# A change to a kernel

A Trainium2 kernel in raw Bass. Each change is traced through the code before it is run; then its result is given, and at the end why.

## The inputs

From the reference program:

~~~python
kernel_name = 'mk_recurrent_d1_jaxref_r2_0768df'
_drawn_inputs = setup_inputs
def setup_inputs(seed: int=0):
    np.random.seed(seed)
    _w = jnp.asarray
    def _L0_attn_setup():
        import jax, jax.numpy as jnp
        import numpy as np
        B, T, D, R = (8, 1024, 1024, 4)
        key = jax.random.key(seed)
        ks = jax.random.split(key, 9)
        u = jax.random.normal(ks[0], (B, T, D), dtype=jnp.float32)
        a = 3.0 + 0.2 * jax.random.uniform(ks[1], (D,), dtype=jnp.float32)
        b = 0.02 * jax.random.normal(ks[2], (D,), dtype=jnp.float32)
        c = 0.02 * jax.random.normal(ks[3], (D,), dtype=jnp.float32)
        d = 0.02 * jax.random.normal(ks[4], (D,), dtype=jnp.float32)
        gate_w = jax.random.normal(ks[5], (D, D), dtype=jnp.float32) / np.float32(np.sqrt(D))
        gate_b = jnp.zeros((D,), dtype=jnp.float32)
        d_lr_u = 0.02 * jax.random.normal(ks[6], (D, R), dtype=jnp.float32)
        d_lr_v = 0.02 * jax.random.normal(ks[7], (R, D), dtype=jnp.float32)
        return {'u': u, 'a': a, 'b': b, 'c': c, 'd': d, 'gate_w': gate_w, 'gate_b': gate_b, 'd_lr_u': d_lr_u, 'd_lr_v': d_lr_v}
    _L0_attn_in = _L0_attn_setup()
    def _L0_ffn_setup():
        import jax, jax.numpy as jnp
        import numpy as np
        TOP_K = 2
        key = jax.random.key(seed)
        ks = jax.random.split(key, 5)
        B, S, D, INTER, E = (4, 1024, 1024, 1024, 8)
        x = jax.random.normal(ks[0], (B, S, D), dtype=jnp.float32)
        w1 = jax.random.normal(ks[1], (INTER, D), dtype=jnp.float32) * (1.0 / np.sqrt(D))
        w3 = jax.random.normal(ks[2], (INTER, INTER), dtype=jnp.float32) * (1.0 / np.sqrt(INTER))
        w2 = jax.random.normal(ks[3], (D, INTER), dtype=jnp.float32) * (1.0 / np.sqrt(INTER))
        wr = jax.random.normal(ks[4], (E, D), dtype=jnp.float32) * (1.0 / np.sqrt(D))
        return {'x': x, 'w1': w1, 'w3': w3, 'w2': w2, 'wr': wr}
    _L0_ffn_in = _L0_ffn_setup()
    _d = {'L0_attn_u': _L0_attn_in['u'], 'L0_attn_a': _L0_attn_in['a'], 'L0_attn_b': _L0_attn_in['b'], 'L0_attn_c': _L0_attn_in['c'], 'L0_attn_d': _L0_attn_in['d'], 'L0_attn_gate_w': _L0_attn_in['gate_w'], 'L0_attn_gate_b': _L0_attn_in['gate_b'], 'L0_attn_d_lr_u': _L0_attn_in['d_lr_u'], 'L0_attn_d_lr_v': _L0_attn_in['d_lr_v'], 'L0_ffn_w1': _L0_ffn_in['w1'], 'L0_ffn_w3': _L0_ffn_in['w3'], 'L0_ffn_w2': _L0_ffn_in['w2'], 'L0_ffn_wr': _L0_ffn_in['wr']}
    _x0 = _d['L0_attn_u']
    _d['L0_attn_u'] = jax.random.normal(jax.random.fold_in(jax.random.key(seed), 1), (4, 1024, 1024), dtype=_x0.dtype)
    del _x0
    return _d
def setup_inputs(seed=0):
    import zlib
    import numpy as np
    out = dict(_drawn_inputs(seed))
    spreads = {'L0_attn_gate_b': (0.0, 0.8)}
    factors = {'L0_attn_a': 8.0,
     'L0_attn_b': 8.0,
     'L0_attn_c': 8.0,
     'L0_attn_gate_w': 4.385,
     'L0_attn_d_lr_u': 8.0,
     'L0_attn_d_lr_v': 8.0,
     'L0_ffn_w1': 7.842,
     'L0_ffn_w3': 2.955,
     'L0_ffn_wr': 8.0}
    for name, (base, spread) in spreads.items():
        noise = np.random.default_rng([zlib.crc32(name.encode()), seed]).standard_normal(out[name].shape)
        drawn = base * np.exp(spread * noise) if base else spread * noise
        out[name] = jnp.asarray(drawn.astype(out[name].dtype))
    for name, factor in factors.items():
        out[name] = (out[name] * factor).astype(out[name].dtype)
    return out
~~~

## The kernel

This version passes the check below. Parts that the changes do not touch are left out, as marked.

~~~python
from contextlib import ExitStack
import concourse.bass as bass
from concourse import mybir
P = 128
D = 1024
KT = D // P
TOK = 4096
SEQ = 1024
UT = 1024
HT = 512
E = 8
RANK = 4
EPS = 1e-5
Q = 32
NQ = P // Q
QC = D // NQ
NU = 4
GATE = 4
# ... lines 19 to 21 left out
RAW = 2
SOURCE = {L2: 2, L2 + 1: 3, L2 + 2: 0, L2 + 3: 1}
FOLDED = tuple(n for n in SOURCE if SOURCE[n] < RAW)
JOBS = [(u, r) for u in (2, 3, 0, 1) for r in range(KT)] + [("wr", 0)]
JOBS += [("w1", r) for r in range(KT)]
PLACES = 9
BANKS = 5
# ... lines 29 to 34 stand in the diff
CA, CB, CC, CD, CG, CU, CV, CW, CN = 0, 8, 16, 24, 32, 40, 72, 104, 360
CHAINS = ((0, 1), (2,), (3, 4), (5, 6))
# ... lines 37 to 39 left out
BLK = {"a": (0, 0), "c": (1, 0), "b": (0, 1), "d": (1, 1)}
# ... lines 41 to 69 left out
        self.eng = eng
        self.seen = {}
    def wait_ge(self, sem, value):
        if value > self.seen.get(id(sem), 0):
            self.seen[id(sem)] = value
            self.eng.wait_ge(sem, value)
def counts(*names):
    return {name: k + 1 for k, name in enumerate(names)}
# ... lines 78 to 97 left out
HI = counts(*((0, i) for i in (2, 4, 5, 6)), *((n, i) for n in range(1, NN) for i in range(7)))
LO = HI
TS = counts(*((0, k) for k in (2, 4, 1)), *((n, k) for n in range(1, NN) for k in (1, 2, 4, 3)))
SS = counts(*((0, k) for k in (1, 2, 4)), *((w, k) for w in (1, 2) for k in (1, 3, 2, 4)))
WH = counts(*((0, p) for p in (4, 2, 5, 6)), *((1, p) for p in range(5)), (2, 0), (1, 5), (2, 1), (1, 6),
            *((2, p) for p in range(2, 7)))
WO = counts(*((0, p) for p in (2, 4, 5, 6)), *((w, p) for w in (1, 2) for p in range(7)))
# ... lines 105 to 110 stand in the diff
BACK = (counts(*range(RAW, GATE)), counts(*range(RAW, GATE), *((n, h) for n in FOLDED for h in range(2))))
PIECES = {"a": 4, "c": 2}
PART = counts(*((b, k) for b in "ac" for k in range(PIECES[b])))
HALVES = (slice(0, 2), slice(2, 4))
def program(nc, x, xT, xa, wB, w11, w1, wr, w2T, small, out):
    loads, loaded = {}, [0] * PLACES
    for n in range(NN):
        for b in "acbd" if n else "bd":
# ... lines 119 to 125 left out
    for n in range(NN):
        for c, chain in enumerate(chains(n)):
            for j in range(4):
                b = (4 * (4 * n + c + (n > 0)) + j) % BANKS
                for i in chain:
                    bank[(n, i, j)] = b
                    before_in_bank[(n, i, j)] = held[b]
# ... lines 133 to 138 stand in the diff
    pr_d = nc.dram_tensor("pr_d", (P, RANK), F32).ap()
    with ExitStack() as ctx:
        def sb(name, shape, dt=F32):
            return ctx.enter_context(nc.sbuf_tensor(name, shape, dt))
        def ps(name, shape):
            return ctx.enter_context(nc.psum_tensor(name, shape, F32))
        def sem(name):
            return ctx.enter_context(nc.semaphore(name))
        def both(name):
            with nc.sbuf_tensor(name + "f", [P, 4, HT], F32) as f:
                pass
# ... lines 150 to 156 stand in the diff
                with nc.sbuf_tensor("tail", [P, 4, HT], F32) as tail:
                    pass
            X.append(both(f"x{q}"))
        s1 = sb("s1", [P, 4, HT])
        u3 = sb("u3", [P, 4, HT])
        rows = sb("rows", [P, 2, D])
        bcs = [sb(f"bc{h}", [P, 2, HT]) for h in range(2)]
        cst = sb("cst", [P, CN])
        L = sb("L", [P, TOK // P, E])
        lg = sb("lg", [P, KT * Q])
        mhalf = sb("mhalf", [P, 4])
        iota = sb("iota", [P, E])
        mvu = sb("mvu", [P, 2 * NU, Q])
        nm = sb("nm", [P, 1])
        acs = sb("acs", [P, 2 * NU, 2, 4])
        ws = sb("ws", [P, KT])
        wrs = sb("wrs", [P, 1])
        sw = sb("sw", [P, E])
        hb = sb("hb", [P, KT])
        aa = sb("aa", [P, KT])
# ... lines 177 to 182 stand in the diff
        y = sb("y", [P, KT, Q])
        mvs = sb("mvs", [P, Q])
        def w_f(p, part):
            return W[p][part][0][:, :, :]
        def w_r(p, part):
            return W[p][part][1][:, :, :]
        def w_from(w, p):
            return {0: w_f(2, 1), 1: w_f(6, 1), 2: w_f(6, 0)}.get(p, w_f(p, 1)) if w == 0 else w_f(p, 1)
        def piece(buf, c0, m, n):
            return buf[:, c0:c0 + m * n].rearrange("p (m n) -> p m n", n=n)
        Pz = bcs[0][:, :, :].rearrange("p a n -> p (a n)").rearrange("p (t q) -> p t q", q=Q)
# ... lines 194 to 204 left out
        wr32 = cst[:, CW:CW + KT * Q].rearrange("p (k e) -> p k e", e=Q)
# ... lines 206 to 211 left out
        lgp = [ps(f"lgp{i}", [P, HT]) for i in range(2)]
# ... lines 213 to 217 left out
        s_cst = sem("s_cst")
        s_po = sem("s_po")
        s_pz = sem("s_pz")
        s_xs = [sem(f"s_xs{b}") for b in "acbd"]
# ... lines 222 to 234 left out
        s_td = sem("s_td")
        s_hq = sem("s_hq")
# ... lines 237 to 242 stand in the diff
        s_s = sem("s_s")
        s_sws = sem("s_sws")
# ... lines 245 to 247 left out
        s_mm = sem("s_mm")
# ... lines 249 to 258 left out
        s_lq = sem("s_lq")
        s_rt = sem("s_rt")
# ... lines 261 to 297 left out
        def xf(n, name):
            return X[PLACE[n][name][0]][0][:, :, :]
        def xr(n, name):
            return X[PLACE[n][name][0]][1][:, :, :]
        def in_group(v, q):
            return v.rearrange("p (j q i) -> p q j i", q=NQ, i=Q)[:, q, :, :]
        def done(g):
            return 4 * (g + 1)
        def vacated(on, n, name):
# ... lines 307 to 313 left out
            elif was == "T1":
                on.wait_ge(s_t, TS[(0, 1)])
                on.wait_ge(s_lq, LQ[(0, "b")])
# ... lines 317 to 319 left out
            else:
                on.wait_ge(s_mm, done(was))
        def raw_in(on, n, b):
            if n == 0 and b in "ac":
                for s in s_x0[b]:
                    on.wait_ge(s, 16)
            elif RAW <= n < GATE:
                on.wait_ge(s_ln, LN[(n, b)])
            elif n in FOLDED:
                on.wait_ge(s_fs, FOLD[(n, b)])
            else:
                loaded_in(on, n, b)
# ... lines 332 to 336 left out
        def w_in(on, w, i):
# ... lines 338 to 342 left out
            else:
                on.wait_ge(s_wo, WO[(w, i)])
        def part_in(on, b, k):
            on.wait_ge(s_xo0, PART[(b, k)])
# ... lines 347 to 352 stand in the diff
            return 8 * n + 4 * i + j + 1
        def sl(n, i, j):
            return 12 * (n - RAW) + 4 * (i - 4) + j + 1
        def c_buf(n, i, j):
            if i == 1 and n >= L2:
                return xf(n, "p")[:, j, :]
# ... lines 359 to 362 left out
            return xf(n, "o")[:, j, :] if n < L2 else xt[:, j, :]
# ... lines 364 to 415 left out
        def _(eng):
            on = Waits(eng)
            def row(q):
                if q >= 2:
                    job_done(on, q - 2)
                of, r = JOBS[q]
# ... lines 422 to 428 left out
                eng.dma_start(job_buf(q)[0:E, :] if of == "wr" else job_buf(q), src).then_inc(s_row[q % 2], 16)
            def sums_out():
                job_done(on, JOBS.index(("wr", 0)))
                eng.dma_start(sw_d, wrs[0:E, :]).then_inc(s_sws, 16)
# ... lines 433 to 435 left out
            def first_block(b, k):
                src = xa[k] if b == "a" else part(xT[BATCH[0], 1, 0], b, k)
                eng.dma_start(part(xf(0, b), b, k), src).then_inc(s_x0[b][k], 16)
            def first_weights(b, k):
                eng.dma_start(part(w_from(0, 1), b, k), part(wB[0, 0, 1], b, k)).then_inc(s_w0[b][k], 16)
            def weights(w, p, o, k):
                if w:
                    on.wait_ge(s_mm, done(7 * ((GATE, L2)[w - 1] - 1) + p))
                eng.dma_start(w_f(p, 1), wB[w, o - 1, k - 1]).then_inc(s_wl[p], 16)
            def load(n, b):
                kh, h = BLK[b]
# ... lines 447 to 449 left out
                elif n == GATE:
                    on.wait_ge(s_xs["acbd".index(b)], 16)
# ... lines 452 to 457 left out
                eng.dma_start(xf(n, b), src).then_inc(s_pl[loads[(n, b)][0]], 16)
            def save(b):
                raw_in(on, RAW, b)
                kh, h = BLK[b]
                eng.dma_start(xh_d[kh, h], xf(RAW, b)).then_inc(s_xs["acbd".index(b)], 16)
            def stats_out(s):
                on.wait_ge(s_mvs, MV[s])
                to = mv_d[s].rearrange("r (t q i) -> q (r t) i", q=NQ, i=Q)
                for q in range(NQ):
                    eng.dma_start(to[q], mvs[Q * q:Q * q + 8, :]).then_inc(s_mvd, 16)
            def stats_back(n, h):
                s = 2 * n + h if n < GATE else 2 * SOURCE[n] + h
                on.wait_ge(s_mvd, 16 * NQ * MV[s])
# ... lines 471 to 488 left out
            def keep_back(k):
                n, i = KEPT[k]
                o, h = OUT_OF[i]
                on.wait_ge(s_mm, done(HOME[k][3]))
# ... lines 493 to 498 stand in the diff
            def parts_back():
                on.wait_ge(s_ps, 16)
                eng.dma_start(bcs[1][:, 1, :], pr_d.rearrange("p r -> (p r)").partition_broadcast(P)).then_inc(s_at, 16)
            def copy(s):
                r0, r1 = max(E, s * P), (s + 1) * P
# ... lines 504 to 512 left out
            eng.dma_start(cst[:, :], small).then_inc(s_cst, 16)
# ... lines 514 to 516 left out
            for t in range(4, len(TILES)):
# ... lines 518 to 568 left out
                        row(q)
                if (n, p, j) in turned_at:
# ... lines 571 to 576 stand in the diff
                    sums_back()
                if (n, p, j) in save_at:
# ... lines 579 to 583 left out
                if n == NN - 1:
                    if at == (4, 0):
# ... lines 586 to 588 left out
                        for q in range(NQ):
                            eng.dma_start(x8[rows8[q], :], x[0:E, q * QC:(q + 1) * QC]).then_inc(s_x8, 16)
                    if at == (2, 0):
                        on.wait_ge(s_mm, done(7 * (NN - 1) + 1))
# ... lines 593 to 595 left out
                    if at == (4, 1):
                        on.wait_ge(s_oz, 1)
                        on.wait_ge(s_yt, 1)
                        for q in range(NQ):
                            for g in range(NQ):
                                eng.dma_start(y8[rows8[q], :].rearrange("e (k c) -> e k c", c=P)[:, :, Q * g:Q * (g + 1)],
# ... lines 602 to 605 left out
            for q in range(NQ - 1):
                eng.dma_start(out[0:E, q * QC:(q + 1) * QC], fin[rows8[q], :]).then_inc(s_out, 16)
            on.wait_ge(s_cp, 16 * (TOK // P))
            on.wait_ge(s_out, 16 * NQ)
        @block.gpsimd
        def _(eng):
            on = Waits(eng)
            eng.memset(mhalf[:, :], -0.5).then_inc(s_po, 1)
# ... lines 614 to 619 stand in the diff
                ins.then_inc(s_po, 1)
                on.wait_ge(s_po, count[0])
            def deviations(s):
                job_done(on, 4 * MV[s] - 1)
                eng.tensor_scalar(mvu[:, s, 0:4], acs[:, s, 0, :], 1.0 / D, None, ALU.mult)
                link(eng.tensor_scalar(mvu[:, s, 4:8], acs[:, s, 1, :], 1.0 / D, EPS, ALU.mult, ALU.add))
# ... lines 626 to 630 left out
            eng.memset(y[:, :, E:Q], 0.0).then_inc(s_y, 1)
            on.wait_ge(s_mm, done(TAIL_AFTER))
            eng.memset(tb[:, 0:D + QC], 0.0).then_inc(s_oz, 1)
        @block.scalar
        def _(eng):
            on = Waits(eng)
            count = [0]
            def link(ins):
                count[0] += 1
                ins.then_inc(s_ac, 1)
                on.wait_ge(s_ac, count[0])
# ... lines 642 to 645 left out
            def row_sums(q):
                job_loaded(on, q)
                of, r = JOBS[q]
                buf = job_buf(q)
                if of == "w1":
                    eng.activation(buf, buf, ACT.Copy, accum_out=ws[:, r:r + 1]).then_inc(s_st2, 1)
                    return
                if of == "wr":
                    eng.activation(buf[0:E, :], buf[0:E, :], ACT.Copy, accum_out=wrs[0:E, :]).then_inc(s_st2, 1)
# ... lines 655 to 659 left out
            def first_block(b, k):
                on.wait_ge(s_x0[b][k], 16)
                eng.activation(part(xr(0, "h" + "01"[b == "c"]), b, k), part(xf(0, b), b, k), ACT.Copy).then_inc(s_xh0, 1)
            def first_weights(b, k):
                p = "ac".index(b)
                on.wait_ge(s_w0[b][k], 16)
                if (b, k) == ("a", 0):
                    eng.activation(w_r(0, 0)[:, 0, 2 * P:HT], w_from(0, 0)[:, 0, 2 * P:HT], ACT.Copy).then_inc(s_wh0, 1)
                    return
                eng.activation(part(w_r(p, 0), b, k), part(w_from(0, p), b, k), ACT.Copy).then_inc(s_wh0, 1)
            def high3(e):
                vacated(on, 0, "h3")
# ... lines 672 to 677 stand in the diff
                eng.activation(w_r(3, 0)[:, of, :], w_f(3, 1)[:, of, :], ACT.Copy).then_inc(s_wq, 1)
            def activated(n, b):
                on.wait_ge(s_fd, FOLD[(n, b)])
                eng.activation(xf(n, b), xf(n, b), ACT.Silu, scale=-1.0).then_inc(s_fs, 1)
            def high(n, i):
                vacated(on, n, f"h{i}")
                if i in (0, 1, 6):
                    raw_in(on, n, x_from(n, i))
                else:
                    on.wait_ge(s_t, TS[(n, {2: 2, 3: 3, 4: 4, 5: 1}[i])])
                eng.activation(xr(n, f"h{i}"), xf(n, x_from(n, i)), ACT.Copy).then_inc(s_hi, 1)
            def weights(w, p):
# ... lines 690 to 693 left out
                if (w, p) == (0, 6):
                    on.wait_ge(s_wo, WO[(0, 2)])
                eng.activation(w_r(p, 0), w_from(w, p), ACT.Copy).then_inc(s_wh, 1)
            def evict(n, i, j):
                bk = main[bank[(n, i, j)]][:, :]
                if i == 0:
                    on.wait_ge(s_mm, mm(n, i, j))
                    if n:
                        c_gone(on, n - 1, 6, j)
                    eng.activation(s1[:, j, :], bk, ACT.Copy).then_inc(s_pa, 1)
                elif (n, i) == (0, 3):
                    on.wait_ge(s_mm, mm(n, i, j))
                    c_gone(on, 0, 1, j)
                    eng.activation(u3[:, j, :], bk, ACT.Copy).then_inc(s_p3, 1)
                elif i == 1:
                    on.wait_ge(s_mm, mm(n, i, j))
# ... lines 710 to 713 left out
                    if n == GATE:
                        on.wait_ge(s_hb, 1)
                        eng.activation(c_buf(n, i, j), bk, ACT.Tanh, bias=hb[:, j:j + 1], scale=0.5).then_inc(s_pa, 1)
                    elif n < RAW:
                        eng.activation(c_buf(n, i, j), bk, ACT.Copy).then_inc(s_pa, 1)
                    else:
                        eng.activation(c_buf(n, i, j), bk, ACT.Silu).then_inc(s_pa, 1)
                elif i in OUT_OF and n >= RAW:
                    on.wait_ge(s_pv, pv(n, i, j))
                    c, o = c_buf(n, i, j), OUT_OF[i][0]
                    if n == GATE:
                        on.wait_ge(s_hb, 1)
                        eng.activation(c, c, ACT.Tanh, bias=hb[:, 4 * o + j:4 * o + j + 1], scale=0.5).then_inc(s_sl, 1)
# ... lines 727 to 751 left out
            for t in range(4, len(TILES)):
# ... lines 753 to 757 left out
                if n == 0:
# ... lines 759 to 774 left out
                    if at == (6, 2):
                        high(1, 1)
# ... lines 777 to 782 stand in the diff
                    if at == (0, 0):
                        activated(n, "b")
# ... lines 785 to 788 left out
                if at == (0, 0) and n == GATE:
                    on.wait_ge(s_cst, 16)
                    eng.activation(hb[:, :], cst[:, CG:CG + KT], ACT.Copy, scale=0.5).then_inc(s_hb, 1)
                    eng.activation(aa[:, :], cst[:, CA:CA + KT], ACT.Tanh).then_inc(s_hb, 1)
                if at == (1, 0) and n == GATE:
                    on.wait_ge(s_dl, 1)
                    eng.activation(th, dl, ACT.Tanh, scale=0.5).then_inc(s_th, 1)
# ... lines 796 to 838 left out
            eng.dma_start(out[0:E, q * QC:(q + 1) * QC], fin[rows8[q], :]).then_inc(s_out, 16)
        @block.tensor
        def _(eng):
# ... lines 842 to 850 left out
            def first_product(k):
                xh, xl = xr(0, "h0"), xr(0, "l0")
                wh, wl = w_r(0, 0), w_r(0, 1)
                out_of = [main[bank[(0, 0, j)]][:, :] for j in range(4)]
                js = [slice(j * P, (j + 1) * P) for j in range(4)]
                if k == 3:
                    part_in(on, "a", k)
                    for j in range(4):
                        three(out_of[j], wh[:, k, js[j]], wl[:, k, js[j]], xh[:, k, :], xl[:, k, :], False,
                              False).then_inc(s_mm, 1)
# ... lines 861 to 877 left out
            def second_product(k):
                xh, xl = xr(0, "h1"), xr(0, "l1")
                wh, wl = w_r(1, 0), w_r(1, 1)
                part_in(on, "c", k * PIECES["c"] // 4)
                for j in range(4):
                    bank_free(on, 0, 1, j)
                    js = slice(j * P, (j + 1) * P)
                    ins = three(main[bank[(0, 1, j)]][:, :], wh[:, k, js], wl[:, k, js], xh[:, k, :], xl[:, k, :],
                                False, k == 3)
                    if k == 3:
                        ins.then_inc(s_mm, 1)
            def product(n, i, j):
# ... lines 890 to 893 left out
                    w_in(on, w, i)
                    x_in(on, n, i)
# ... lines 896 to 901 stand in the diff
                        on.wait_ge(s_wz, k // 2 + 1)
                        on.wait_ge(s_lz, k // 2 + 1)
                    first, last = begins and k == 0, ends and k == 3
                    if n < L2:
                        ins = three(o, wh[:, k, js], wl[:, k, js], xh[:, k, :], xl[:, k, :], first, last)
                    else:
                        ins = three(o, xh[:, k, js], xl[:, k, js], wh[:, k, :], wl[:, k, :], first, last)
                ins.then_inc(s_mm, 1)
            def logits(n, b):
                kh, h = BLK[b]
                on.wait_ge(s_cst, 16)
                raw_in(on, n, b)
                if n and kh == 0:
                    on.wait_ge(s_rt, 2 * n + h - 1)
                for k in range(4):
                    for q in range(NQ):
# ... lines 918 to 923 stand in the diff
                on.wait_ge(s_pz, 2)
                on.wait_ge(s_rt, 2 * NU)
# ... lines 926 to 928 left out
                for j in of:
# ... lines 930 to 934 left out
                    for q in range(NQ):
                        ins = eng.matmul(acc[o][Q * q:Q * (q + 1), 0:P].rearrange("p (k i) -> p k i", i=Q),
# ... lines 937 to 939 left out
            def last_product(o, e):
# ... lines 941 to 944 left out
                for k in range(4 * o, 4 * o + 4):
                    for q in range(NQ):
                        r = q * QC + P * e
                        ins = eng.matmul(made8[e][Q * q:Q * (q + 1), :], tb[:, Q * k:Q * (k + 1)], w2f[:, k, r:r + P],
                                         start=(k == 4), stop=(k == 3))
                return ins
# ... lines 951 to 955 left out
            for t in range(7, len(TILES)):
# ... lines 957 to 959 left out
                    product(*tile_of(t))
                if n == 0:
# ... lines 962 to 970 stand in the diff
                aggregate(NN - 1, i, range(4)).then_inc(s_ph, 1)
            for e in range(2):
# ... lines 973 to 976 left out
        def _(eng):
            on = Waits(eng)
            count = [0]
            def link(ins):
                count[0] += 1
                ins.then_inc(s_dv, 1)
                on.wait_ge(s_dv, count[0])
            def tt(o, a, b, op):
                return eng.tensor_tensor(o, a, b, op)
            def stats_turned(s):
                on.wait_ge(s_mv, MV[s])
                on.wait_ge(s_po, 3)
                if MV[s] > 1:
                    on.wait_ge(s_mvd, 16 * NQ * (MV[s] - 1))
                eng.transpose(mvs[:, :], mvu[:, s, :]).then_inc(s_mvs, 1)
            def first_block(b, k):
# ... lines 993 to 997 left out
                tt(part(xr(0, "l" + h), b, k), part(xf(0, b), b, k), part(xr(0, "h" + h), b, k).bitcast(F32),
                   ALU.subtract).then_inc(s_xo0, 1)
            def first_weights(b, k):
# ... lines 1001 to 1004 left out
                tt(part(w_r(p, 1), b, k), part(w_from(0, p), b, k), part(w_r(p, 0), b, k).bitcast(F32),
                   ALU.subtract).then_inc(s_wo0, 1)
            def difference(e):
                for b in "bd":
                    raw_in(on, 0, b)
                of = HALVES[e]
                tt(xf(0, "f")[:, of, :], xf(0, "d")[:, of, :], xf(0, "b")[:, of, :], ALU.subtract).then_inc(s_td, 1)
            def low3(e):
                on.wait_ge(s_hq, e + 1)
                vacated(on, 0, "l3")
                of = HALVES[e]
                tt(xr(0, "l3")[:, of, :], xf(0, "f")[:, of, :], xr(0, "h3")[:, of, :].bitcast(F32),
                   ALU.subtract).then_inc(s_lz, 1)
            def weights_difference(e):
# ... lines 1019 to 1021 left out
                of = HALVES[e]
                tt(w_f(3, 1)[:, of, :], w_f(2, 1)[:, of, :], w_f(5, 1)[:, of, :], ALU.subtract).then_inc(s_sd, 1)
            def low_weights3(e):
                on.wait_ge(s_wq, e + 1)
                of = HALVES[e]
                tt(w_r(3, 1)[:, of, :], w_f(3, 1)[:, of, :], w_r(3, 0)[:, of, :].bitcast(F32), ALU.subtract).then_inc(s_wz, 1)
            def normalize(n, b):
                h = BLK[b][1]
                loaded_in(on, n, b)
                on.wait_ge(s_bc[h], 16 * BACK[h][n])
# ... lines 1032 to 1037 stand in the diff
                loaded_in(on, n, b)
                on.wait_ge(s_bc[1], 16 * BACK[1][(n, h)])
                job_done(on, len(JOBS) - 1)
                mean, rstd = bcs[1][:, 0, :], bcs[1][:, 1, :].unsqueeze(1).to_broadcast([P, 4, HT])
                for j in range(4):
                    o = 4 * kh + j
                    ins = eng.scalar_tensor_tensor(v[:, j, :], mean, ws[:, o:o + 1], v[:, j, :], ALU.mult, ALU.subtract)
                link(ins)
                tt(v, v, rstd, ALU.mult).then_inc(s_fd, 1)
            def low(n, i):
                on.wait_ge(s_hi, HI[(n, i)])
                if i < 2:
                    vacated(on, n, f"l{i}")
                    raw_in(on, n, x_from(n, i))
# ... lines 1052 to 1054 left out
                elif i != 6:
                    on.wait_ge(s_t, TS[(n, {2: 4, 3: 3, 4: 4, 5: 1}[i])])
# ... lines 1057 to 1063 stand in the diff
            def x_sum(n, k):
                a, b, c, d = (xf(n, q) for q in "abcd")
                f = xf(n, "f")
                aside = 1 < n < GATE
                if (n, k) == (0, 2):
                    raw_in(on, 0, "a")
                    on.wait_ge(s_hq, 2)
                    on.wait_ge(s_lz, 2)
                    tt(f, f, a, ALU.add).then_inc(s_t, 1)
                elif k == 1:
                    raw_in(on, n, "a")
                    raw_in(on, n, "b")
# ... lines 1076 to 1079 left out
                        on.wait_ge(s_lo, LO[(n, 0)])
                    else:
# ... lines 1082 to 1088 stand in the diff
                        vacated(on, n, "f")
                    raw_in(on, n, "d")
                    on.wait_ge(s_t, TS[(n, 1)])
# ... lines 1092 to 1098 stand in the diff
                elif k == 3:
# ... lines 1100 to 1106 stand in the diff
                else:
                    raw_in(on, n, "c")
# ... lines 1109 to 1112 left out
                    else:
                        on.wait_ge(s_xo0, PART[("c", 1)])
# ... lines 1115 to 1121 stand in the diff
                    return w_f(p, 1)
                if k == 1:
                    if w == 0:
                        on.wait_ge(s_sd, 2)
                        on.wait_ge(s_wl[4], wloads[(0, 4)])
                        tt(lo_of(5), lo_of(5), lo_of(4), ALU.add).then_inc(s_s, 1)
                    else:
                        for p in (3, 4):
                            on.wait_ge(s_wl[p], wloads[(w, p)])
                        on.wait_ge(s_mm, done(7 * ((GATE, L2)[w - 1] - 1) + 5))
                        tt(lo_of(5), lo_of(3), lo_of(4), ALU.add).then_inc(s_s, 1)
                elif k == 3:
                    on.wait_ge(s_wl[2], wloads[(w, 2)])
                    on.wait_ge(s_s, SS[(w, 1)])
                    tt(lo_of(3), lo_of(2), lo_of(3), ALU.subtract).then_inc(s_s, 1)
                elif k == 2:
# ... lines 1138 to 1140 left out
                    tt(w_from(w, 2), lo_of(5), lo_of(2), ALU.subtract).then_inc(s_s, 1)
                else:
# ... lines 1143 to 1147 left out
                    tt(lo_of(6), lo_of(6), w_from(w, 2), ALU.subtract).then_inc(s_s, 1)
            def low_weights(w, p):
# ... lines 1150 to 1156 left out
                tt(w_r(p, 1), w_from(w, p), w_r(p, 0).bitcast(F32), ALU.subtract).then_inc(s_wo, 1)
            def evict(n, i, j):
# ... lines 1159 to 1161 left out
                on.wait_ge(s_mm, mm(n, i, j))
# ... lines 1163 to 1188 left out
                tt(dst, old, bk, ALU.add).then_inc(s_pv, 1)
            def upper(j):
                on.wait_ge(s_p3, j + 1)
                on.wait_ge(s_pv, pv(0, 2, j))
                tt(u3[:, j, :], u3[:, j, :], s1[:, j, :], ALU.add).then_inc(s_pv, 1)
            def gated(i, j):
# ... lines 1195 to 1200 left out
                first8 = (u3 if i == 1 else xf(GATE, "o"))[:, :, 0:E]
                ins = eng.scalar_tensor_tensor(buf, buf, 1.0, xt[:, k % 4, :], ALU.add, ALU.mult,
                                               accum_out=us[:, h, e:e + 1])
                if h == 0 and j == 3:
                    link(ins)
                    ins = eng.tensor_scalar(ug8[:, 4 * o:4 * o + 4, :], first8, 0.5, None, ALU.mult)
                ins.then_inc(s_gx, 1)
            def logits_turned(c):
# ... lines 1209 to 1216 stand in the diff
                on.wait_ge(s_mv, len(MV))
                for s in range(2 * RAW):
                    of = L[:, 4 * s:4 * s + 4, :]
                    mean, rstd = (mvu[:, s, 4 * e:4 * e + 4].unsqueeze(2).to_broadcast([P, 4, E]) for e in range(2))
                    part_ = piece(lg[:, 0:P], 32 * s, 4, E)
                    link(tt(part_, mean, sw[:, :].unsqueeze(1).to_broadcast([P, 4, E]), ALU.mult))
                    link(tt(of, of, part_, ALU.subtract))
                    link(tt(of, of, rstd, ALU.mult))
            def each(v):
                return v.unsqueeze(2).to_broadcast([P, TOK // P, E])
            def two_greatest():
                on.wait_ge(s_rt, 2 * NU)
                on.wait_ge(s_ln, LN[(GATE - 1, "d")])
                number = iota[:, :].unsqueeze(1).to_broadcast([P, TOK // P, E])
                of = L[:, :, :]
                for r in range(2):
# ... lines 1233 to 1237 left out
                    if r == 0:
                        link(eng.scalar_tensor_tensor(rest, chosen[0], -3.0e38, of, ALU.mult, ALU.add))
                        of = rest
                tt(dl, top[:, 0, :], top[:, 1, :], ALU.subtract).then_inc(s_dl, 1)
            def shares():
# ... lines 1243 to 1248 left out
                tt(Pz[:, :, 0:E], chosen[0], chosen[1], ALU.add).then_inc(s_pz, 1)
            def mean_of_gated():
                on.wait_ge(s_cst, 16)
# ... lines 1252 to 1256 left out
                eng.tensor_reduce(prs[:, :], pr[:, :, :].rearrange("p k r -> p r k"), AX.X, ALU.add).then_inc(s_um, 1)
# ... lines 1258 to 1291 left out
            eng.tensor_copy(part(xr(0, "h0"), "a", 0), part(xf(0, "a"), "a", 0)).then_inc(s_xd, 1)
            on.wait_ge(s_w0["a"][0], 16)
            for q in range(2):
                of = slice(q * P, (q + 1) * P)
                eng.tensor_copy(w_r(0, 0)[:, 0, of], w_from(0, 0)[:, 0, of]).then_inc(s_wc, 1)
# ... lines 1297 to 1311 left out
            for t in range(4, len(TILES)):
# ... lines 1313 to 1357 left out
                if n == L2 and at in ((0, 0), (0, 1)):
                    gated(6, 2 + j)
# ... lines 1360 to 1366 stand in the diff
                if n in FOLDED and at == (0, 0):
                    fold(n, "d")
                if n > L2 and at == (0, 1):
                    low(n, 1)
                if at == (0, 1):
# ... lines 1372 to 1382 stand in the diff
                if at == ((2, 1) if n < L2 else (2, 3)):
                    low(n, 4)
# ... lines 1385 to 1395 left out
                if RAW <= m < GATE:
                    if at == (3, 3):
# ... lines 1398 to 1404 stand in the diff
                if m <= L2 and at == (6, 1):
                    low(m, 1)
# ... lines 1407 to 1436 left out
                if n == L2:
                    if at == (1, 2):
# ... lines 1439 to 1444 stand in the diff
            on.wait_ge(s_x8, 16 * NQ)
            on.wait_ge(s_ye, 16 * NQ * NQ)
            for e in range(2):
                of = slice(e * P, (e + 1) * P)
                on.wait_ge(s_fe, e + 1)
                link(tt(fin[:, of], gate8[:, of], y8[:, of], ALU.mult))
                tt(fin[:, of], fin[:, of], x8[:, of], ALU.add).then_inc(s_fin, 1)
# ... lines 1452 to 1480 left out
~~~

## The check

Each version is built for the chip and then run in the instruction-level simulator with its race detector on. The run must end, and the outputs must be finite and agree with the reference within bounds. A version can fail by a data race, a semaphore race, a deadlock, NaN or inf, wrong values, a read of memory that it has not written, or a refusal by the build. The simulator fills memory that was never written with NaN and refuses most reads of bytes that still belong to an earlier tile.

## Change 1, to the kernel above

~~~diff
--- before.py
+++ after.py
@@ -29,6 +29,8 @@
 F32 = mybir.dt.float32
 F32R = mybir.dt.float32r
 U32 = mybir.dt.uint32
+F16 = mybir.dt.float16
+BF16 = mybir.dt.bfloat16
 ALU = mybir.AluOpType
 ACT = mybir.ActivationFunctionType
 AX = mybir.AxisListType
@@ -105,6 +107,9 @@
 LN = counts(*((n, b) for n in range(RAW, GATE) for b in "acbd"))
 LQ = counts(*((n, b) for n in range(GATE) for b in "acbd"))
 FOLD = counts(*((n, b) for n in FOLDED for b in "acbd"))
+SHIFT = 1024.0
+SPLIT = counts(*((n, b) for n in range(RAW, GATE) for b in "acbd"))
+SPLIT_AT = {"a": (5, 0), "c": (5, 1), "b": (6, 0), "d": (6, 1)}
 PH = counts(*((NN - 1, i) for i in (4, 5, 1, 6)))
 GX = counts(*((i, j) for i in OUT_OF for j in range(4)))
 MV = counts(*(2 * u + h for u in (2, 3, 0, 1) for h in range(2)))
@@ -133,6 +138,7 @@
                     held[b] = (n, i, j)
     xh_d = nc.dram_tensor("xh_d", (2, 2, P, 4, HT), F32).ap()
     H_d = nc.dram_tensor("H_d", (NU, 2, 2, P, 4, HT), F32).ap()
+    V_d = nc.dram_tensor("V_d", (2, 2, P, 4, HT), F32).ap()
     G_d = nc.dram_tensor("G_d", (NU - 1, 2, 2, P, 4, HT), F32).ap()
     sw_d = nc.dram_tensor("sw_d", (E, 1), F32).ap()
     mv_d = nc.dram_tensor("mv_d", (2 * NU, 2, HT), F32).ap()
@@ -150,7 +156,16 @@
             return f, sb(name + "r", [P, 4, HT], F32R)
         with nc.sbuf_tensor("w2f", [P, KT, D], F32) as w2f:
             pass
-        W = [(both(f"wh{p}"), both(f"wl{p}")) for p in range(7)]
+        W, halves = [], {}
+        for p in range(7):
+            parts = []
+            for e in range(2):
+                for b in SPLIT_AT:
+                    if SPLIT_AT[b] == (p, e):
+                        with nc.sbuf_tensor(f"split{b}", [P, 2, 4, HT], F16) as halves[b]:
+                            pass
+                parts.append(both("wh wl".split()[e] + str(p)))
+            W.append(parts)
         X = []
         for q in range(PLACES):
             if q == TAIL:
@@ -177,6 +192,8 @@
         us = sb("us", [P, 2, KT])
         um = sb("um", [P, KT])
         prs = sb("prs", [P, RANK])
+        wrb = sb("wrb", [P, KT, Q], BF16)
+        wrest = sb("wrest", [P, KT, E])
         rr = sb("rr", [P, RANK])
         de = sb("de", [P, KT])
         ug8 = sb("ug8", [P, KT, E])
@@ -237,6 +254,12 @@
         s_lz = sem("s_lz")
         s_sd = sem("s_sd")
         s_wq = sem("s_wq")
+        s_c16 = sem("s_c16")
+        s_l16 = sem("s_l16")
+        s_zb = sem("s_zb")
+        s_wb = sem("s_wb")
+        s_vs = sem("s_vs")
+        s_vl = [sem(f"s_vl{p}") for p in range(2)]
         s_wz = sem("s_wz")
         s_wh = sem("s_wh")
         s_wo = sem("s_wo")
@@ -347,6 +370,14 @@
             on.wait_ge(s_wo0, PART[(b, k)])
         def mm(n, i, j):
             return 4 * rank(n, i) + j + 1
+        def split_free(on, n, b):
+            on.wait_ge(s_mm, done(7 * (n - 1) + SPLIT_AT[b][0]))
+            on.wait_ge(s_vs, 64)
+        def read_raw(on, n, b):
+            if n < RAW:
+                on.wait_ge(s_lq, LQ[(n, b)])
+            else:
+                on.wait_ge(s_l16, SPLIT[(n, b)])
         def pv(n, i, j):
             return 20 * n + 4 * (i - 2) + j + 1
         def pa(n, i, j):
@@ -493,6 +524,14 @@
                 for j in range(4):
                     c_gone(on, n, i, j)
                 eng.dma_start(kept(k), G_d[n - L2, o, h]).then_inc(s_gl[k], 16)
+            def keep_weights(k):
+                on.wait_ge(s_wo, WO[(0, 5 + k)])
+                for e in range(2):
+                    eng.dma_start(V_d[k, e], w_r(5 + k, e).bitcast(F32)).then_inc(s_vs, 16)
+            def weights_back(n, k):
+                on.wait_ge(s_lq, LQ[(n, "d")])
+                for e in range(2):
+                    eng.dma_start(w_r(5 + k, e).bitcast(F32), V_d[k, e]).then_inc(s_vl[k], 16)
             def parts_out():
                 on.wait_ge(s_um, 1)
                 eng.dma_start(pr_d, prs[:, :]).then_inc(s_ps, 16)
@@ -571,6 +610,10 @@
                     stats_out(turned_at[(n, p, j)])
                 if (n, p, j) in back_at:
                     stats_back(*back_at[(n, p, j)])
+                if n == 1 and at in ((0, 2), (1, 0)):
+                    keep_weights(at[0])
+                if RAW <= n < GATE and at in ((2, 2), (2, 3)):
+                    weights_back(n, at[1] - 2)
                 if n == GATE - 1 and at == (2, 0):
                     sums_out()
                 if n == GATE - 1 and at == (3, 0):
@@ -614,6 +657,7 @@
             eng.iota(iota[:, :], pattern=[[-1, E]], base=E, channel_multiplier=0,
                      allow_small_or_imprecise_dtypes=True).then_inc(s_po, 1)
             eng.memset(mvu[:, :, 8:Q], 0.0).then_inc(s_po, 1)
+            eng.memset(wrb[:, :, :], 0.0).then_inc(s_zb, 1)
             count = [3]
             def link(ins):
                 count[0] += 1
@@ -672,6 +716,10 @@
                 on.wait_ge(s_td, e + 1)
                 of = HALVES[e]
                 eng.activation(xr(0, "h3")[:, of, :], xf(0, "f")[:, of, :], ACT.Copy).then_inc(s_hq, 1)
+            def split_high(n, b):
+                split_free(on, n, b)
+                raw_in(on, n, b)
+                eng.activation(halves[b][:, 0, :, :], xf(n, b), ACT.Copy, scale=SHIFT).then_inc(s_c16, 1)
             def weights3(e):
                 on.wait_ge(s_sd, e + 1)
                 of = HALVES[e]
@@ -777,6 +825,16 @@
                     if (n, p, j) in job_at:
                         row_sums(job_at[(n, p, j)])
                     continue
+                if RAW <= m < GATE:
+                    if at == (6, 1):
+                        split_high(m, "a")
+                    if at == (6, 2):
+                        split_high(m, "c")
+                if RAW <= n < GATE:
+                    if at == (0, 1):
+                        split_high(n, "b")
+                    if at == (1, 0):
+                        split_high(n, "d")
                 if n > L2 and at == (0, 0):
                     high(n, 1)
                 if n in FOLDED:
@@ -896,6 +954,8 @@
                 xh, xl = xr(n, f"h{i}"), xr(n, lo_place(n, i))
                 wh, wl = w_r(i, 0), w_r(i, 1)
                 js = slice(j * P, (j + 1) * P)
+                if RAW <= n < GATE and i > 4:
+                    on.wait_ge(s_vl[i - 5], 32 * (n - RAW + 1))
                 begins, ends = (i in [c[e] for c in chains(n)] for e in (0, -1))
                 for k in range(4):
                     if (n, i) == (0, 3):
@@ -918,6 +978,19 @@
                         ins = eng.matmul(lgp[h][Q * q:Q * (q + 1), 0:P].rearrange("p (j i) -> p j i", i=Q),
                                          wr32[:, 4 * kh + k, :], in_group(xf(n, b)[:, k, :], q),
                                          start=(kh == 0 and k == 0), stop=(kh == 1 and k == 3))
+                ins.then_inc(s_lq, 1)
+            def logits_split(n, b):
+                kh, h = BLK[b]
+                on.wait_ge(s_wb, 1)
+                on.wait_ge(s_l16, SPLIT[(n, b)])
+                if kh == 0:
+                    on.wait_ge(s_rt, 2 * n + h - 1)
+                for k in range(4):
+                    for e in range(2):
+                        for q in range(NQ):
+                            ins = eng.matmul(lgp[h][Q * q:Q * (q + 1), 0:P].rearrange("p (j i) -> p j i", i=Q),
+                                             wrb[:, 4 * kh + k, :], in_group(halves[b][:, e, k, :], q),
+                                             start=(kh == 0 and k == 0 and e == 0), stop=(kh == 1 and k == 3 and e == 1))
                 ins.then_inc(s_lq, 1)
             def aggregate(n, i, of):
                 o, h = OUT_OF[i]
@@ -962,9 +1035,12 @@
                     if at == (1, 3):
                         for b in "acbd":
                             logits(0, b)
-                if n in (1, 2, 3) and at == (0, 3):
+                if n == 1 and at == (0, 3):
                     for b in "acbd":
                         logits(n, b)
+                if RAW <= n < GATE and at == (2, 1):
+                    for b in "acbd":
+                        logits_split(n, b)
             for n, i in KEPT:
                 aggregate(n, i, range(4))
             for i in (4, 5, 1, 6):
@@ -1032,6 +1108,22 @@
                 mean, rstd = (bcs[h][:, r, :].unsqueeze(1).to_broadcast([P, 4, HT]) for r in range(2))
                 link(tt(xf(n, b), xf(n, b), mean, ALU.subtract))
                 tt(xf(n, b), xf(n, b), rstd, ALU.mult).then_inc(s_ln, 1)
+            def split_low(n, b):
+                on.wait_ge(s_c16, SPLIT[(n, b)])
+                eng.scalar_tensor_tensor(halves[b][:, 1, :, :], xf(n, b), SHIFT, halves[b][:, 0, :, :], ALU.mult,
+                                         ALU.subtract).then_inc(s_l16, 1)
+            def router_split():
+                on.wait_ge(s_cst, 16)
+                on.wait_ge(s_zb, 1)
+                link(eng.tensor_scalar(wrest[:, :, :], wr32[:, :, 0:E], 1.0 / SHIFT, None, ALU.mult))
+                for e in range(3):
+                    of = wrb[:, :, E * e:E * (e + 1)]
+                    ins = eng.tensor_copy(of, wrest[:, :, :])
+                    if e == 2:
+                        ins.then_inc(s_wb, 1)
+                        return
+                    link(ins)
+                    link(tt(wrest[:, :, :], wrest[:, :, :], of, ALU.subtract))
             def fold(n, b):
                 kh, h = BLK[b]
                 v = xf(n, b)
@@ -1057,7 +1149,7 @@
                 else:
                     raw_in(on, n, "d")
                     if n < GATE:
-                        on.wait_ge(s_lq, LQ[(n, "d")])
+                        read_raw(on, n, "d")
                     if n == RAW:
                         on.wait_ge(s_xs[3], 16)
                 tt(xr(n, lo_place(n, i)), xf(n, x_from(n, i)), xr(n, f"h{i}").bitcast(F32), ALU.subtract).then_inc(s_lo, 1)
@@ -1082,7 +1174,7 @@
                         on.wait_ge(s_xo0, PART[("a", 3)])
                         on.wait_ge(s_t, TS[(0, 2)])
                     if n < GATE and not aside:
-                        on.wait_ge(s_lq, LQ[(n, "a")])
+                        read_raw(on, n, "a")
                     tt(f if aside else a, b, a, ALU.subtract).then_inc(s_t, 1)
                 elif k == 2:
                     if not aside:
@@ -1092,7 +1184,7 @@
                     if aside:
                         on.wait_ge(s_hi, HI[(n, 0)])
                         on.wait_ge(s_lo, LO[(n, 0)])
-                        on.wait_ge(s_lq, LQ[(n, "a")])
+                        read_raw(on, n, "a")
                     if n == RAW:
                         on.wait_ge(s_xs[0], 16)
                     tt(a if aside else f, d, f if aside else a, ALU.subtract).then_inc(s_t, 1)
@@ -1100,7 +1192,7 @@
                     raw_in(on, n, "d")
                     on.wait_ge(s_t, TS[(n, 1)])
                     if n < GATE:
-                        on.wait_ge(s_lq, LQ[(n, "b")])
+                        read_raw(on, n, "b")
                     if n == RAW:
                         on.wait_ge(s_xs[2], 16)
                     tt(b, d, b, ALU.subtract).then_inc(s_t, 1)
@@ -1115,7 +1207,7 @@
                     if n == RAW:
                         on.wait_ge(s_xs[1], 16)
                     if n < GATE:
-                        on.wait_ge(s_lq, LQ[(n, "c")])
+                        read_raw(on, n, "c")
                     tt(c, c, a if aside else f, ALU.subtract).then_inc(s_t, 1)
             def w_sum(w, k):
                 def lo_of(p):
@@ -1209,8 +1301,13 @@
                 on.wait_ge(s_lq, 2 * (c + 1))
                 on.wait_ge(s_rt, c)
                 flat = lg[:, 0:P]
+                of = flat.rearrange("p (j e) -> p j e", e=Q)
                 link(eng.transpose(flat, lgp[c % 2][:, 0:P]))
-                eng.tensor_copy(L[:, 4 * c:4 * c + 4, :], flat.rearrange("p (j e) -> p j e", e=Q)[:, :, 0:E]).then_inc(s_rt, 1)
+                if c < 2 * RAW:
+                    eng.tensor_copy(L[:, 4 * c:4 * c + 4, :], of[:, :, 0:E]).then_inc(s_rt, 1)
+                    return
+                link(tt(of[:, :, E:2 * E], of[:, :, E:2 * E], of[:, :, 2 * E:3 * E], ALU.add))
+                tt(L[:, 4 * c:4 * c + 4, :], of[:, :, 0:E], of[:, :, E:2 * E], ALU.add).then_inc(s_rt, 1)
             def logits_normalized():
                 on.wait_ge(s_rt, 2 * NU)
                 on.wait_ge(s_swl, 16)
@@ -1360,7 +1457,7 @@
                 if n == GATE - 1 and at == (4, 1):
                     logits_normalized()
                 if n in (1, 2, 3):
-                    if at == (1, 3):
+                    if at == ((2, 2) if n >= RAW else (1, 3)):
                         logits_turned(2 * n)
                     if at == (3, 0):
                         logits_turned(2 * n + 1)
@@ -1372,11 +1469,14 @@
                     x_sum(n, 1)
                 if RAW <= n < GATE and at == (0, 2):
                     normalize(n, "d")
+                    split_low(n, "b")
                 if at == (0, 3):
                     x_sum(n, 2)
                     x_sum(n, 4)
                 if at == (1, 1):
                     low(n, 2)
+                    if RAW <= n < GATE:
+                        split_low(n, "d")
                     x_sum(n, 3)
                 if at == ((1, 3) if n < L2 else (2, 1)):
                     low(n, 3)
@@ -1398,7 +1498,10 @@
                         normalize(m, "a")
                     if at == (4, 2):
                         normalize(m, "c")
+                    if at == (6, 2):
+                        split_low(m, "a")
                     if at == (6, 3):
+                        split_low(m, "c")
                         normalize(m, "b")
                 if m < NN and at == ((5, 3) if m in FOLDED else (5, 2)):
                     low(m, 0)
@@ -1439,6 +1542,8 @@
                         mean_of_gated()
                 if n == L2 + 1 and at == (1, 1):
                     attention()
+                if n == 1 and at == (2, 2):
+                    router_split()
             evict(NN - 1, 6, 3)
             aggregate_turned(1)
             aggregate_turned(0)
~~~

### Trace

1. Hunks in order.
 - Constants: F16, BF16, `SHIFT`, `SPLIT` (order a, c, b, d for n = 2, 3), `SPLIT_AT`.
 - DRAM `V_d` (2,2,P,4,HT) F32.
 - `halves[b]`, [P,2,4,512] F16, laid over wh5, wl5, wh6, wl6.
 - SBUF `wrb` (BF16) and `wrest`.
 - Semaphores s_c16, s_l16, s_zb, s_wb, s_vs, s_vl[2].
 - Helpers `split_free`, `read_raw`.
 - Sync queue: `keep_weights` at n=1, `weights_back` at n=2,3.
 - GpSimd: memset of `wrb`.
 - Scalar: `split_high`.
 - Tensor: s_vl wait in `product`, `logits_split` at (2,1); `logits` kept for n=1.
 - Vector: `split_low`, `router_split`, `read_raw` in `low` and `x_sum`, three-part sum in `logits_turned`, which moves to (2,2).

2. Is the overlay the right size? One half buffer is 2·4·512·2 = 8192 B per partition. `both` then reserves 4·512·4 = 8192 B at the released address. The context exits before `parts.append(both(...))`, so "splita" lies on wh5 exactly, c on wl5, b on wh6, d on wl6. No neighbour is touched.

3. Space is tight, so it is added in bytes. W 14·8192 = 114688; X 9·8192 = 73728; s1 and u3 16384; rows 8192; bcs 8192: total 221184. The small tensors: cst 1440, L 1024, lg 1024, mvu 1024, y 1024, acs 256, ug8 256, mvs 128, the rest about 344: about 6520. Old total is about 227704, new with 512 + 256 is 228472; rounding small tensors up to 32 B adds about 104. 224 KiB is 229376, so it likely fits. The old total already exceeds 208 KiB, so this kernel is not held to the DMA-scratch figure. Some lines after `wr32` are left out and could hold another tensor.

4. Are wh5..wl6 saved before being overwritten? `keep_weights(0)` waits `WO[(0, 5)]`, `keep_weights(1)` waits `WO[(0, 6)]`. `low_weights` reads the high half to write the low one, so both are complete. Four DMAs each add 16 to s_vs; `split_free` waits 64, the full count. The DMA page of the Trainium skill says only the full count means all data landed; 64 is that for all four.

5. Are products of the previous n finished with the weights? `split_free(2, "a")` waits done(7·1+5) = 4·13 = 52, after product (1,5). For b and d, done(13) = 56, after (1,6). For n=3: done(19) and done(20), after (2,5) and (2,6), which themselves waited on s_vl for the restored weights. The order restore → product → split is therefore carried by semaphores.

6. Restore: `weights_back` waits `LQ[(n, "d")]`, the last logits matmul of n, and matmuls complete in program order. `logits_split` waits s_l16, whose producer waited s_c16. So every access of halves precedes the DMA write. `product` waits 32·(n-RAW+1): 32 at n=2, 64 at n=3, on each s_vl[k]. The n=3 DMAs are issued only after LQ[(3,"d")], long after the first 32. No partial count can pass. For GATE, the weight load of p = 6 waits done(7·3+6), after the last restore is consumed.

7. Does the restored dtype hold? The save bitcasts F32R to F32 and the restore does the same into F32R storage, with equal dtypes at both ends, so no DMA cast. The bits were already rounded when first written. Whether the builder demands an F32R-typed writer before an F32R matmul is something on which the Trainium skill does not say anything; this stays a residual risk.

8. Counter order. Scalar issues a at (6,1) and c at (6,2) of n-1 (m = n), b at (0,1), d at (1,0): matches SPLIT. Vector issues a (6,2), c (6,3), b (0,2), d (1,1): matches too. For m=2 then 3 the counts reach 4 and 8.

9. Deadlock check at n=2. `split_high` a needs LN a (vector, (4,x)) and product (1,5): both earlier. `split_high` b needs LN b from vector (6,3) and product (1,6). `split_high` d at (1,0) needs LN d from vector (0,2); vector at (0,2) needs s_c16 for b, from scalar (0,1). Vector (1,1) needs scalar (1,0). Tensor (2,1) needs vector (1,1). Vector `logits_turned(4)` at (2,2) needs s_lq 10, reached in tensor (2,1). Sync (2,2) then needs s_lq 12, and product 5 needs sync. No back edge among printed lines. Had `logits_turned` stayed at (1,3) vector would have sat ahead of tensor's (2,1) work, yet the move resolves that. Sync loads placed before (2,2) are left out; one waiting on product (n,5) would close a cycle, but nothing printed does so.

10. Raw x: who overwrites it? `x_sum` k=2 writes a after `read_raw(a)`; k=4 writes c at (0,3) after SPLIT c, issued at (6,3); k=3 writes b at (1,1), after split b at (0,2); `low(n, 6)` comes after `low(n, 4)`, well after split d. s_l16 covers scalar's read as well, because `split_low` waited s_c16. Tensor no longer reads raw x for n = 2, 3, so dropping the s_lq wait there loses nothing. n=1 still takes s_lq.

11. `wrb`: gpsimd zeroes it and increments s_zb; `router_split` waits it and s_cst. Parts land in columns 0:8, 8:16, 16:24, each step linked, the last increments s_wb. The columns 24:32 remain zero, so transposed rows are finite. The memset uses its own semaphore, leaving `count = [3]` valid for s_po.

12. `logits_split` operands: stationary [128,32] bf16, moving [128,4,32] fp16, output 32 partitions × 128 fp32 in one quadrant per q. `start` is set only at kh=0, k=0, e=0, once per quadrant; the zero region is bank × quadrant, so q groups do not clear each other. Stop is at kh=1, k=3, e=1. Bank reuse: a waits s_rt 2n-1, b waits 2n; at n=2 those are 3 and 4, i.e. turned(2) and turned(3). While vector reads lgp[0], tensor writes lgp[1]: different banks. The fp16/bf16 pair is two 16-bit types; no printed rule forbids it.

13. Values: normalized x up to about 6, times 1024 is about 6100, under fp16's 65504. The high half has 11 bits and the remainder another 11, about 2^-24 relative. Three bf16 parts of wr/1024 hold 24 bits. The scales cancel. `logits_turned` adds columns 8:16 and 16:24, then 0:8; links separate the steps, and `c < 2 * RAW` keeps n = 0, 1 on the single-part path. That is close to fp32, so the top-two choice should hold.

14. Weighing. No fault was found in order or values. The riskiest new access is the F16 overlay on wh5..wl6, closed by `on.wait_ge(s_vl[i - 5], 32 * (n - RAW + 1))` with `split_free`. Remaining doubts, in order: a refusal over F32-typed writes to F32R operands or over space, then a cycle through unseen sync loads. The forecast is a pass.

Verdict before the run: it passes the check (chance of passing: 76 in 100).

### Result

The version passed the check. It also gave the right result on a Trainium2 chip.

## Why change 1 passed

A near version read memory that it had not written, or went out of bounds:

~~~text
RuntimeError: Attempt to read data for sbuf tensor wh5f (id: 28) accessed memory that's potentially conflicting with
  - wh5r (line 148, 
~~~

From that version to this one:

~~~diff
--- before.py
+++ after.py
@@ -528,9 +528,9 @@
                 on.wait_ge(s_wo, WO[(0, 5 + k)])
                 for e in range(2):
-                    eng.dma_start(V_d[k, e], w_f(5 + k, e)).then_inc(s_vs, 16)
+                    eng.dma_start(V_d[k, e], w_r(5 + k, e).bitcast(F32)).then_inc(s_vs, 16)
             def weights_back(n, k):
                 on.wait_ge(s_lq, LQ[(n, "d")])
                 for e in range(2):
-                    eng.dma_start(w_f(5 + k, e), V_d[k, e]).then_inc(s_vl[k], 16)
+                    eng.dma_start(w_r(5 + k, e).bitcast(F32), V_d[k, e]).then_inc(s_vl[k], 16)
             def parts_out():
                 on.wait_ge(s_um, 1)
~~~

The place most likely to break is the overlay. `halves[b]` shares the bytes of wh5, wl5, wh6 and wl6, so the level-0 weights must be saved, overwritten and restored. Each tensor from `both` also has two names for the same bytes, `f` (F32) and `r` (F32R).

`low_weights` writes the low part through `w_r(p, 1)`, and scalar writes the high part through `w_r(p, 0)`. The last writer before the save is therefore the `r` tensor. This version saves with `w_r(5 + k, e).bitcast(F32)`, reading under the name that was written, and restores under the name that the matmuls read through `wh, wl = w_r(i, 0), w_r(i, 1)`.

The near version saved through `w_f(5 + k, e)`. Its message says the read of `wh5f` is "potentially conflicting with" `wh5r`: the bytes belonged to the other name. The rule comes from the message and the check's statement about bytes of another tile. The near version's restore through `w_f` would likely have met the same refusal at the matmul; not run.

Order is held by `on.wait_ge(s_vs, 64)` before the overwrite, `LQ[(n, "d")]` before the restore, and `32 * (n - RAW + 1)` before the products.

The trace in hindsight. Steps 4 to 6 decided the order of save, overwrite and restore, and their counts recount: done(12) = 52, done(13) = 56, 64 on s_vs, 32 and 64 on each s_vl. Step 7 quoted both bitcasts but asked only about dtype and rounding; it did not ask which name owned the bytes, the point on which the near version failed.

Step 9 is false in "LN a (vector, (4,x))": vector runs `normalize(m, "a")` at (3,3), and the one at (4,2) is c. Both still come before scalar's (6,1), so the conclusion stands.

The pass settles the doubts over space, F32-typed writes to F32R operands and a cycle. Steps 3 and 9 rested partly on left-out lines.

To carry over. When a change saves and restores a buffer that has two typed names over the same bytes, check that the save reads the name last written and the restore writes the name the next reader uses, as well as the semaphore counts.
